# A change to a kernel

A Trainium2 kernel in raw Bass. Each change is traced through the code before it is run; then its result is given, and at the end why.

## The inputs

From the reference program:

~~~python
kernel_name = 'mk_gps_d1_gnn_r8_85a073'
~~~

The reference program's inputs, by name, type and shape:

~~~text
x: float32 [1250, 1024]
src: int32 [41250]
dst: int32 [41250]
L0_gnn_W: float32 [1024, 1024]
L0_gnn_b: float32 [1024]
L0_mix_Wq: float32 [1024, 1024]
L0_mix_bq: float32 [1024]
L0_mix_Wk: float32 [1024, 1024]
L0_mix_bk: float32 [1024]
L0_mix_Wv: float32 [1024, 1024]
L0_mix_bv: float32 [1024]
L0_mix_Wo: float32 [1024, 1024]
L0_mix_bo: float32 [1024]
L0_ffn_w1_w: float32 [512, 1024]
L0_ffn_w1_s: float32 [512]
L0_ffn_w2_w: float32 [512, 1024]
L0_ffn_w2_s: float32 [512]
L0_ffn_h1_w: float32 [512, 512]
L0_ffn_h1_s: float32 [512]
L0_ffn_h2_w: float32 [512, 512]
L0_ffn_h2_s: float32 [512]
L0_ffn_w3_w: float32 [1024, 512]
L0_ffn_w3_s: float32 [1024]
~~~

## The kernel

This version passes the check below. Parts that the changes do not touch are left out, as marked.

~~~python
from contextlib import ExitStack
import concourse.bass as bass
from concourse import mybir
F32 = mybir.dt.float32
F32R = mybir.dt.float32r
BF16 = mybir.dt.bfloat16
F16 = mybir.dt.float16
I32 = mybir.dt.int32
U16 = mybir.dt.uint16
I16 = mybir.dt.int16
ALU = mybir.AluOpType
ACT = mybir.ActivationFunctionType
AX = mybir.AxisListType
RMAX = bass.bass_isa.ReduceOp.max
P = 128
N = 1250
D = 1024
HID = 512
E = 41250
NT = -(-N // P)
KD = D // P
KH = HID // P
HALF = 512
NCH = -(-E // P)
ROWS_P, ROWS_T = 108, 3
NCH_PAD = 336
STATIC_CHUNKS = 6
EXTRA_CHUNKS = 2
EX_COL = 64
PAIRS = STATIC_CHUNKS // 2
OH_BUFS = 3
KEY_BUFS = 4
WIN = 16
WCOLS = WIN * NT
NWIN = NT * P // WIN
WPT = P // WIN
CHUNKS = [(0, 418), (418, 416), (834, 416)]
RING = 10
STAGE = 4
HI_ACT = 64
LO_POOL = 10
LO_DVE = 40
WO_BUFS = 4
PH_BUFS = 3
XR_BUFS = 3
EXACT_COUNT = 4096
LN_EPS = 1e-5
DEN_EPS = 1e-6
NEVER = 2000
BIG = 400.0
KV0, Q0, G0, M0, A0, B0, C0, D0, E0 = 0, 32, 48, 64, 72, 80, 88, 92, 96
NSLICE = 104
GATED = [(2 * s + f, c) for s in range(2) for c in range(3) for f in range(2)]
def rows(t):
    return min(P, N - t * P)
def units():
    u = [("kv", s, t) for s in range(4) for t in range(NT)]
    u += [("z", i) for i in range(2)]
    u += [("q", f, c) for f in range(KD) for c in range(3)]
    u += [("h", 0, t) for t in range(NT)]
    u += [("agg", 0, t) for t in range(NT)]
    u += [("h", 1, t) for t in range(NT)]
    u += [("m", 0, p) for p in range(KD)]
    u += [("agg", 1, t) for t in range(NT)]
    u += [("mix", 0, t) for t in range(2)]
    u += [("m", 1, p) for p in range(KD)]
    u += [("mix", 0, t) for t in range(2, NT)]
    u += [("mix", 1, t) for t in range(NT)]
    for f, c in GATED:
        u += [("a", f, c), ("b", f, c)]
    u += [("g1", f, c) for c in range(3) for f in range(KH)]
    u += [("g2", f, c) for c in range(3) for f in range(KH)]
    u += [("y", t, h) for t in range(NT) for h in range(2)]
    return {name: i for i, name in enumerate(u)}
UNIT = units()
NBANK = 3
SLAB_END = {KV0 + KD * s + KD - 1: UNIT["kv", s, NT - 1] for s in range(4)}
SLAB_END.update({Q0 + KD - 1: UNIT["q", 3, 2], Q0 + 2 * KD - 1: UNIT["q", 7, 2]})
SLAB_END.update({G0 + KD * (h + 1) - 1: UNIT["h", h, NT - 1] for h in range(2)})
SLAB_END.update({M0 + KD - 1: UNIT["mix", 0, NT - 1], A0 + KD - 1: UNIT["b", 1, 2], B0 + KD - 1: UNIT["b", 3, 2],
                 C0 + KH - 1: UNIT["g1", KH - 1, 2], D0 + KH - 1: UNIT["g2", KH - 1, 2]})
def windows_of(step):
    if 10 <= step < 40:
        g, j = divmod(step - 10, 3)
        return list(range(8 * g + 3 * j, 8 * g + min(3 * j + 3, 8)))
    return []
def sums_of(step):
    return step + 1 + (step + 1) // NT
def tile_ended(step):
    return [w // WPT for w in windows_of(step) if w % WPT == WPT - 1]
def build(nc, x, src_cols, dst_cols, dst_rows, wslices, wo, bkv, bq, gb, bo, scales, w3s, out):
    with ExitStack() as ctx:
        def sb(name, shape, dt, where=ctx):
            return where.enter_context(nc.sbuf_tensor(name, shape, dt))
        def sem(name):
            return ctx.enter_context(nc.semaphore(name))
        PS = ctx.enter_context(nc.psum_tensor("PS", [P, 8, 512], F32))
        act_t = sb("act_t", [P, 2, KD, N], F32R)
        ring = sb("ring", [P, RING, 2, 512], F32R)
        stage = sb("stage", [P, STAGE, 512], F32)
        ident = sb("ident", [P, P], F32)
        ones = sb("ones", [P, P], F32)
        st_blk = sb("st_blk", [P, KD, P], F32)
        dinv = sb("dinv", [P, NT], F32)
        deg = sb("deg", [P, 4, NT], F32)
        bq_sb = sb("bq_sb", [P, KD], F32)
        scl = sb("scl", [P, 4, KH], F32)
        stats = sb("stats", [P, 2, 12], F32)
        mv = sb("mv", [P, 2, 2], F32)
        ln = sb("ln", [P, 2, 6], F32)
        cmx = sb("cmx", [P, 16], F32)
        big_i = sb("big_i", [P, 1], I32)
        more_i = sb("more_i", [P, 1], I32)
        bounds = sb("bounds", [P, 2 * NWIN], I32)
        wo_sb = sb("wo_sb", [P, WO_BUFS, 512], F32)
        ph_in = sb("ph_in", [P, PH_BUFS, 418], F32)
        with ExitStack() as r2:
            oh_src = sb("oh_src", [P, OH_BUFS, PAIRS, P, 2], BF16, r2)
            oh_dst = sb("oh_dst", [P, OH_BUFS, PAIRS, WCOLS, 2], BF16, r2)
            iota_2 = sb("iota_2", [P, WCOLS, 2], I16, r2)
            kraw = sb("kraw", [P, KEY_BUFS, WPT, STATIC_CHUNKS, 2], F32, r2)
            key_off = sb("key_off", [P, NWIN, 2], I16, r2)
            ex_src = sb("ex_src", [P, EXTRA_CHUNKS, P], BF16, r2)
            ex_dst = sb("ex_dst", [P, EXTRA_CHUNKS, WCOLS], BF16, r2)
            ctile = sb("ctile", [P, 2, NT, P], U16, r2)
# ... lines 126 to 133 left out
            ksum = sb("ksum", [P, D], F32, r2)
            iota_c = sb("iota_c", [P, WCOLS], F16, r2)
            ident_u = sb("ident_u", [P, P], U16, r2)
            csum = sb("csum", [P, 2, P], F32, r2)
        with ExitStack() as r2:
            hs = sb("hs", [P, 2, NT, 512], F32R, r2)
        with ExitStack() as r2:
            m1 = sb("m1", [P, 2, KD, 512], F32R, r2)
        hid_t = sb("hid_t", [P, 2, KH, N], F32R)
        sb("pad2", [P, 2 * NT * 512 - 2 * KH * N], F32)
        with ExitStack() as r3:
            xrow = sb("xrow", [P, 2, D], F32, r3)
            xn = sb("xn", [P, 2, D], F32, r3)
            e_src = sb("e_src", [P, NCH_PAD], I32, r3)
            e_dst = sb("e_dst", [P, NCH_PAD], I32, r3)
            e_hi = sb("e_hi", [P, NCH_PAD], I32, r3)
            d_rows = sb("d_rows", [P, ROWS_T, P], I32, r3)
            d_rng = sb("d_rng", [P, 2, ROWS_T], F32, r3)
            d_id = sb("d_id", [P, 2, ROWS_T], F32, r3)
            thr = sb("thr", [P, NWIN], F32, r3)
            score = sb("score", [P, 2, NWIN, ROWS_T], F32, r3)
            smax = sb("smax", [P, 2 * NWIN], F32, r3)
            sall = sb("sall", [P, 2 * NWIN], F32, r3)
            iota_i = sb("iota_i", [P, WCOLS], I32, r3)
            kvb = sb("kvb", [P, 2, 512], F32, r3)
        with ExitStack() as r3:
            zblk = sb("zblk", [P, KD, P], F32, r3)
            qmin = sb("qmin", [P, 2, 418], F32, r3)
            qexp = sb("qexp", [P, 2, 418], F32, r3)
            qrel = sb("qrel", [P, 2, 418], F32, r3)
            rec = sb("rec", [P, 2, 418], F32, r3)
            phiq = sb("phiq", [P, 2, N], F32, r3)
        with ExitStack() as r3:
            ctu = sb("ctu", [P, 2, NT, P], U16, r3)
            cf = sb("cf", [P, 2, NT, P], F32R, r3)
            clo = sb("clo", [P, NT, P], F32R, r3)
            xh = sb("xh", [P, 2, 512], F32, r3)
            gt = sb("gt", [P, 512], F32, r3)
            gb_sb = sb("gb_sb", [P, 2, 512], F32, r3)
        xr = sb("xr", [P, XR_BUFS, D], F32)
        xn2 = sb("xn2", [P, 2, D], F32)
        sil = sb("sil", [P, 2, 418], F32)
        hb = sb("hb", [P, 2, 418], F32)
        w3s_sb = sb("w3s_sb", [P, D], F32)
        phin_d = nc.dram_tensor("phin_d", [KD, P, N], F32, kind="Internal").ap()
        ct_d = nc.dram_tensor("ct_d", [NT, P, NT * P], U16, kind="Internal").ap()
        x1_d = nc.dram_tensor("x1_d", [N, D], F32, kind="Internal").ap()
        x2_d = nc.dram_tensor("x2_d", [N, D], F32, kind="Internal").ap()
        acc_full = sem("acc_full")
        acc_free = [sem(f"acc_free{b}") for b in range(NBANK)]
        stage_in = [sem(f"stage_in{i}") for i in range(STAGE)]
        w_hi = sem("w_hi")
        w_ready = sem("w_ready")
        w_used = sem("w_used")
        consts = sem("consts")
        edges_in = sem("edges_in")
        small_in = sem("small_in")
        x_in = [sem(f"x_in{i}") for i in range(2)]
        kvb_in = [sem(f"kvb_in{i}") for i in range(2)]
        var_ready = sem("var_ready")
        std_ready = sem("std_ready")
        rstd_ready = sem("rstd_ready")
        xn_ready = sem("xn_ready")
        tr_done = sem("tr_done")
        tr_hi = sem("tr_hi")
        tr_lo = sem("tr_lo")
        score_ready = sem("score_ready")
        bounds_max = sem("bounds_max")
        bounds_ready = sem("bounds_ready")
        keys_ready = sem("keys_ready")
        keys_got = [sem(f"keys_got{i}") for i in range(NT)]
        kcur_ready = sem("kcur_ready")
        kmin_ready = sem("kmin_ready")
        kexp_ready = sem("kexp_ready")
        phik_ready = sem("phik_ready")
        ksum_ready = sem("ksum_ready")
        s_done = sem("s_done")
        st_ready = sem("st_ready")
        z_cleared = sem("z_cleared")
        onehot = sem("onehot")
        adj_done = sem("adj_done")
        cnt_ready = sem("cnt_ready")
        ct_ready = sem("ct_ready")
        csum_ready = sem("csum_ready")
        deg_done = sem("deg_done")
        ct_stored = [sem(f"ct_stored{i}") for i in range(2)]
        ex_ready = sem("ex_ready")
        ex_used = sem("ex_used")
        ex_added = sem("ex_added")
        qmin_ready = sem("qmin_ready")
        qact_ready = sem("qact_ready")
        phiq_ready = sem("phiq_ready")
        den_done = sem("den_done")
        den_read = sem("den_read")
        phin_ready = sem("phin_ready")
        phin_stored = [sem(f"phin_stored{i}") for i in range(2)]
        root_deg = sem("root_deg")
        deg_copied = sem("deg_copied")
        dinv_ready = sem("dinv_ready")
        cmx_ready = sem("cmx_ready")
        cmx_all = sem("cmx_all")
        big_ready = sem("big_ready")
        hs_hi = sem("hs_hi")
        hs_lo = sem("hs_lo")
        ctu_in = [sem(f"ctu_in{i}") for i in range(2)]
        cf_ready = sem("cf_ready")
        clo_ready = sem("clo_ready")
        gb_in = sem("gb_in")
        xh_in = [sem(f"xh_in{i}") for i in range(2)]
        x1_ready = sem("x1_ready")
        x1_stored = [sem(f"x1_stored{i}") for i in range(2)]
        wo_in = [sem(f"wo_in{i}") for i in range(WO_BUFS)]
        m_hi = sem("m_hi")
        ph_loaded = [sem(f"ph_loaded{i}") for i in range(PH_BUFS)]
        ph_hi = sem("ph_hi")
        ph_lo = sem("ph_lo")
        xr_in = [sem(f"xr_in{i}") for i in range(2 * NT)]
        x2_stored = [sem(f"x2_stored{i}") for i in range(2)]
        x2h_stored = [sem(f"x2h_stored{i}") for i in range(2)]
        w3s_in = sem("w3s_in")
        hid_hi = sem("hid_hi")
        hid_lo = sem("hid_lo")
        g_hi = sem("g_hi")
        g_lo = sem("g_lo")
        y_in = [sem(f"y_in{i}") for i in range(XR_BUFS)]
        y_ready = sem("y_ready")
        y_stored = [sem(f"y_stored{i}") for i in range(XR_BUFS)]
        dve_chain = sem("dve_chain")
        pool_chain = sem("pool_chain")
        def bank(i):
            return i % NBANK
        def wait_read(eng, i):
            eng.wait_ge(acc_free[bank(i)], i // NBANK + 1)
        def wait_full(eng, i):
            eng.wait_ge(acc_full, i + 1)
        def slice_ready(k):
            return k + 1 if k < M0 else k + 1 - KD
        def wait_released(eng, k):
            if k in SLAB_END:
                wait_full(eng, SLAB_END[k])
            else:
                eng.wait_ge(w_used, k + 1 - sum(e < k for e in SLAB_END))
        def slot(k):
            return k % RING
        slices = list(range(M0)) + list(range(A0, NSLICE))
        def weight_hi(eng, copy, n):
            k = slices[n]
            eng.wait_ge(stage_in[n % STAGE], 16 * (n // STAGE + 1))
            if k >= RING:
                wait_released(eng, k - RING)
            copy(ring[:, slot(k), 0, :], stage[:, n % STAGE, :]).then_inc(w_hi, 1)
        def weight_lo(eng, n):
            k = slices[n]
            eng.wait_ge(w_hi, n + 1)
            if n:
                eng.wait_ge(w_ready, n)
            eng.tensor_tensor(ring[:, slot(k), 1, :], stage[:, n % STAGE, :],
                              ring[:, slot(k), 0, :].bitcast(F32), ALU.subtract).then_inc(w_ready, 1)
        def xrows(d, t):
            return d[t * P:t * P + rows(t), :]
        block = ctx.enter_context(nc.Block())
        @block.sync
        def _(sp):
            sp.dma_start(xrow[:, 0, :], xrows(x, 0)).then_inc(x_in[0], 16)
            sp.dma_start(xrow[:, 1, :], xrows(x, 1)).then_inc(x_in[1], 16)
            sp.dma_start(e_src[:], src_cols).then_inc(edges_in, 16)
            sp.dma_start(e_dst[:], dst_cols).then_inc(edges_in, 16)
            sp.dma_start(d_rows[0:ROWS_P], dst_rows).then_inc(edges_in, 16)
            for s in range(2):
                sp.dma_start(kvb[:, s, :], bkv[s:s + 1, :].to_broadcast([P, 512])).then_inc(kvb_in[s], 16)
            sp.dma_start(bq_sb[:], bq).then_inc(small_in, 16)
            sp.dma_start(scl[:], scales).then_inc(small_in, 16)
            for t in range(2, NT):
                sp.wait_ge(xn_ready, t - 1)
                sp.dma_start(xrow[0:rows(t), t % 2, :], xrows(x, t)).then_inc(x_in[t % 2], 16)
            def kvb_load(s):
                sp.wait_ge(s_done, (NT + 1) * (s - 1))
                sp.dma_start(kvb[:, s % 2, :], bkv[s:s + 1, :].to_broadcast([P, 512])).then_inc(kvb_in[s % 2], 16)
            def phin_store(f):
                sp.wait_ge(phin_ready, 3 * (f + 1))
                sp.dma_start(phin_d[f], phiq[:, f % 2, :]).then_inc(phin_stored[f % 2], 16)
            def keys_load(dt):
                if dt == 0:
                    sp.wait_ge(bounds_ready, 1)
                    sp.wait_ge(keys_ready, 1)
                if dt >= KEY_BUFS:
                    sp.wait_ge(kcur_ready, dt - KEY_BUFS + 1)
                for j in range(WPT):
                    w = WPT * dt + j
                    first = sp.value_load(bounds[0:1, w:w + 1], min_val=0, max_val=NCH)
                    sp.dma_start(kraw[:, dt % KEY_BUFS, j], keys[:, bass.ds(first, STATIC_CHUNKS), :]).then_inc(keys_got[dt], 16)
            for dt in range(KEY_BUFS):
                keys_load(dt)
            for step in range(64):
                if step in (NT + 1, 2 * NT + 1):
                    kvb_load(step // NT + 1)
                for dt in (tile_ended(step - 1) if step >= 1 else []):
                    sp.wait_ge(ct_ready, dt + 1)
                    sp.dma_start(ct_d[dt], ctile[:, dt % 2].rearrange("p a b -> p (a b)")).then_inc(ct_stored[dt % 2], 16)
# ... lines 333 to 340 left out
            def ctu_load(i):
                if i >= 2:
                    sp.wait_ge(clo_ready, i - 1)
                sp.dma_start(ctu[:, i % 2].rearrange("p a b -> p (a b)"), ct_d[i % NT]).then_inc(ctu_in[i % 2], 16)
            def xh_load(i):
                half, t = divmod(i, NT)
                if i >= 2:
                    sp.wait_ge(x1_stored[i % 2], 16 * (i // 2))
                sp.dma_start(xh[0:rows(t), i % 2, :],
                             x[t * P:t * P + rows(t), half * 512:half * 512 + 512]).then_inc(xh_in[i % 2], 16)
            def gb_load(half):
                if half:
                    sp.wait_ge(x1_ready, NT)
                cols = slice(half * 512, half * 512 + 512)
                sp.dma_start(gb_sb[:, 0, :], gb[:, cols].to_broadcast([P, 512])).then_inc(gb_in, 16)
                sp.dma_start(gb_sb[:, 1, :], bo[:, cols].to_broadcast([P, 512])).then_inc(gb_in, 16)
            def wo_load(i):
                half, p = divmod(i, KD)
                if i >= WO_BUFS:
                    wait_full(sp, UNIT["m", (i - WO_BUFS) // KD, (i - WO_BUFS) % KD])
                sp.dma_start(wo_sb[:, i % WO_BUFS, :], wo[p, :, half * 512:half * 512 + 512]).then_inc(wo_in[i % WO_BUFS], 16)
            def ph_load(i):
                if i >= PH_BUFS:
                    sp.wait_ge(ph_lo, i - PH_BUFS + 1)
                f, c = divmod(i, 3)
                o, n = CHUNKS[c]
                sp.dma_start(ph_in[:, i % PH_BUFS, 0:n], phin_d[f, :, o:o + n]).then_inc(ph_loaded[i % PH_BUFS], 16)
# ... lines 368 to 395 left out
            def xr_load(i):
                half, t = divmod(i, NT)
                b = i % XR_BUFS
                if i >= XR_BUFS:
                    j = i - XR_BUFS
                    if j < NT:
                        sp.wait_ge(x2h_stored[j % 2], 16 * (j // 2 + 1))
                    else:
                        sp.wait_ge(x2_stored[j % 2], 16 * ((j - NT) // 2 + 1))
                        sp.wait_ge(xn_ready, NT + j - NT + 1)
                if half == 0:
                    sp.dma_start(xr[0:rows(t), b, 0:512], x1_d[t * P:t * P + rows(t), 0:512]).then_inc(xr_in[i], 16)
                else:
                    sp.wait_ge(x2h_stored[t % 2], 16 * (t // 2 + 1))
                    sp.dma_start(xr[0:rows(t), b, 0:512], x2_d[t * P:t * P + rows(t), 0:512]).then_inc(xr_in[i], 16)
# ... lines 411 to 413 left out
            for i in range(2 * NT):
# ... lines 415 to 420 left out
                sp.dma_start(x2_d[t * P:t * P + rows(t), cols], xr[0:rows(t), i % XR_BUFS, cols]).then_inc(
                    (x2_stored if half else x2h_stored)[i % 2], 16)
                if i + XR_BUFS < 2 * NT:
                    xr_load(i + XR_BUFS)
            def y_load(t):
                if t >= XR_BUFS:
                    sp.wait_ge(y_stored[t % XR_BUFS], 16 * (t // XR_BUFS))
                sp.dma_start(xr[0:rows(t), t % XR_BUFS, :], xrows(x2_d, t)).then_inc(y_in[t % XR_BUFS], 16)
# ... lines 429 to 438 left out
            for b in range(XR_BUFS):
                sp.wait_ge(y_stored[b], 16 * len(range(b, NT, XR_BUFS)))
        @block.gpsimd
        def _(pool):
            chain = [0]
            def link(ins):
                chain[0] += 1
                ins.then_inc(pool_chain, 1)
                pool.wait_ge(pool_chain, chain[0])
            def load(n):
                pool.dma_start(stage[:, n % STAGE, :], wslices[n]).then_inc(stage_in[n % STAGE], 16)
            for n in range(STAGE):
                load(n)
            link(nc.gpsimd.memset(ident[:], 0.0))
            nc.gpsimd.affine_select(out=ident[:], in_=ident[:], compare_op=ALU.not_equal, fill=1.0, base=0,
                                    pattern=[[-1, P]], channel_multiplier=1).then_inc(consts, 1)
            def weights(n):
                if n >= HI_ACT:
                    weight_hi(pool, nc.gpsimd.tensor_copy, n)
                if n < LO_POOL or n >= LO_DVE:
                    weight_lo(nc.gpsimd, n)
                if n + STAGE < len(slices):
                    pool.wait_ge(w_ready, n + 1)
                    load(n + STAGE)
            for n in range(8):
                weights(n)
            nc.gpsimd.memset(ones[:], 1.0).then_inc(consts, 1)
            nc.gpsimd.memset(st_blk[:], 0.0).then_inc(consts, 1)
            nc.gpsimd.iota(iota_i[:], [[1, WCOLS]], base=0, channel_multiplier=0).then_inc(consts, 1)
            nc.gpsimd.iota(d_id[:, 0, :], [[1, ROWS_T]], base=1, channel_multiplier=ROWS_T,
                           allow_small_or_imprecise_dtypes=True).then_inc(consts, 1)
            nc.gpsimd.iota(d_id[:, 1, :], [[-1, ROWS_T]], base=int(BIG), channel_multiplier=-ROWS_T,
                           allow_small_or_imprecise_dtypes=True).then_inc(consts, 1)
            nc.gpsimd.iota(thr[:], [[WIN, NWIN]], base=0, channel_multiplier=0,
                           allow_small_or_imprecise_dtypes=True).then_inc(consts, 1)
            pool.wait_ge(score_ready, 1)
            nc.gpsimd.partition_all_reduce(sall[:], smax[:], P, RMAX).then_inc(bounds_max, 1)
            for n in range(8, 42):
                weights(n)
            pool.wait_ge(cmx_ready, 1)
            nc.gpsimd.partition_all_reduce(cmx[:, 12:13], cmx[:, 11:12], P, RMAX).then_inc(cmx_all, 1)
            for n in range(42, len(slices)):
                weights(n)
        @block.scalar
        def _(act):
            def ln_root(i):
                act.wait_ge(var_ready, i + 1)
                nc.scalar.activation(ln[0:rows(i % NT), i % 2, 1:2], ln[0:rows(i % NT), i % 2, 0:1],
                                     ACT.Sqrt).then_inc(std_ready, 1)
            def ln_apply(i):
                t = i % NT
                r = rows(t)
                act.wait_ge(rstd_ready, i + 1)
                if i >= 2:
                    act.wait_ge(tr_done, 2 * (i - 1))
                if i < NT:
                    to, of = xn[0:r, i % 2, :], xrow[0:r, i % 2, :]
                else:
                    to, of = xn2[0:r, i % 2, :], xr[0:r, i % XR_BUFS, :]
                nc.scalar.activation(to, of, ACT.Identity, bias=ln[0:r, i % 2, 5:6],
                                     scale=ln[0:r, i % 2, 4:5]).then_inc(xn_ready, 1)
            def transposed_hi(i):
                t = i % NT
                for g in range(2):
                    act.wait_ge(tr_done, 2 * i + g + 1)
                    nc.scalar.activation(
                        act_t[:, 0, 4 * g:4 * g + 4, t * P:t * P + rows(t)],
                        PS[:, 5 + g, :].rearrange("p (a b) -> p a b", a=4)[:, :, 0:rows(t)],
                        ACT.Copy).then_inc(tr_hi, 1)
            def adj_out(w):
                dt, j = divmod(w, WPT)
                act.wait_ge(adj_done, w + 1)
                if j == 0 and dt >= 2:
                    act.wait_ge(ct_stored[dt % 2], 16 * (dt // 2))
                    act.wait_ge(csum_ready, dt - 1)
                nc.scalar.activation(
                    ctile[:, dt % 2, :, j * WIN:(j + 1) * WIN],
                    PS[:, 5 + w % 2, 0:WCOLS].rearrange("p (a b) -> p b a", a=WIN),
                    ACT.Copy).then_inc(cnt_ready, 1)
            def hi(n):
                weight_hi(act, lambda o, i: nc.scalar.activation(o, i, ACT.Copy), n)
# ... lines 520 to 531 left out
            for step in range(40):
# ... lines 533 to 538 left out
                if step % NT == NT - 1:
                    for n in range(step // NT * KD + 10, step // NT * KD + 16):
                        hi(n)
                counted = windows_of(step - 1) if step else []
                for w in counted[:1]:
                    adj_out(w)
# ... lines 545 to 547 left out
                if step >= 2:
                    act.wait_ge(s_done, sums_of(step - 2))
                nc.scalar.activation(vt[0:r, step % 2, :], PS[0:r, bank(u), 256:512],
                                     ACT.Copy).then_inc(acc_free[bank(u)], 1)
                for w in counted[1:]:
                    adj_out(w)
# ... lines 554 to 564 left out
            for i in range(2):
                u = UNIT["z", i]
                wait_full(act, u)
                act.wait_ge(z_cleared, 1)
                z_ps = PS[:, bank(u), :].rearrange("p (a b) -> p a b", a=4)
                nc.scalar.activation(zblk[0:64, 4 * i:4 * i + 4, 0:64], z_ps[0:64, :, 0:64], ACT.Copy)
                nc.scalar.activation(zblk[64:P, 4 * i:4 * i + 4, 64:P], z_ps[64:P, :, 64:P],
                                     ACT.Copy).then_inc(acc_free[bank(u)], 1)
            act.wait_ge(deg_copied, 1)
            nc.scalar.activation(deg[:, 1, :], deg[:, 0, :], ACT.Sqrt).then_inc(root_deg, 1)
            act.wait_ge(small_in, 32)
            for i in range(24):
# ... lines 577 to 585 left out
                nc.scalar.activation(qexp[:, i % 2, 0:n], qmin[:, i % 2, 0:n], ACT.Exp).then_inc(qact_ready, 1)
                nc.scalar.activation(qrel[:, i % 2, 0:n], PS[:, bank(u), 0:n], ACT.Relu,
                                     bias=bq_sb[:, f:f + 1]).then_inc(acc_free[bank(u)], 1)
                if i % 12 == 11:
                    for k in range(48 + 8 * (i // 12), 50 + 8 * (i // 12)):
                        hi(k)
            def h_out(half, t):
                u = UNIT["h", half, t]
                wait_full(act, u)
                if half:
                    wait_full(act, UNIT["agg", 0, NT - 1])
                nc.scalar.activation(hs[0:rows(t), 0, t, :], PS[0:rows(t), bank(u), :], ACT.Copy,
                                     scale=dinv[0:rows(t), t:t + 1]).then_inc(hs_hi, 1)
            def cf_out(i):
                act.wait_ge(ctu_in[i % 2], 16 * (i // 2 + 1))
                if i >= 2:
                    wait_full(act, UNIT["agg", (i - 2) // NT, (i - 2) % NT])
                nc.scalar.activation(cf[:, i % 2], ctu[:, i % 2], ACT.Copy).then_inc(cf_ready, 1)
            act.wait_ge(dinv_ready, 1)
# ... lines 605 to 619 left out
            def m_out(half, p):
                u = UNIT["m", half, p]
                wait_full(act, u)
                to = m1[:, 0, p, :] if half else ring[:, slot(M0 + p), 0, :]
                nc.scalar.activation(to, PS[:, bank(u), :], ACT.Copy).then_inc(m_hi, 1)
            wait_full(act, UNIT["h", 1, NT - 1])
            for p in range(KD):
                m_out(0, p)
            def ph_split(i):
                f, c = divmod(i, 3)
                o, n = CHUNKS[c]
                act.wait_ge(ph_loaded[i % PH_BUFS], 16 * (i // PH_BUFS + 1))
                nc.scalar.activation(act_t[:, 0, f, o:o + n], ph_in[:, i % PH_BUFS, 0:n], ACT.Copy).then_inc(ph_hi, 1)
            for t in range(NT):
                for i in range(3 * t, min(3 * t + 3, 3 * KD)):
                    ph_split(i)
                if t + 2 < NT:
                    cf_out(NT + t + 2)
            wait_full(act, UNIT["agg", 1, NT - 1])
            for p in range(KD):
                m_out(1, p)
# ... lines 641 to 645 left out
            for i, (f, c) in enumerate(GATED):
# ... lines 647 to 649 left out
                if i >= 2:
                    wait_read(act, UNIT["b", *GATED[i - 2]])
                nc.scalar.activation(sil[:, i % 2, 0:n], PS[:, bank(u), 0:n], ACT.Silu,
                                     scale=scl[:, 0, f:f + 1]).then_inc(acc_free[bank(u)], 1)
                if i == 0:
                    transposed_hi(2 * NT - 1)
                wait_read(act, UNIT["b", f, c])
                nc.scalar.activation(hid_t[:, 0, f, o:o + n], hb[:, i % 2, 0:n], ACT.Copy).then_inc(hid_hi, 1)
            for g in range(2):
                for i in range(12):
# ... lines 660 to 666 left out
                    if j >= 2:
                        act.wait_ge(g_lo, j - 1)
                    nc.scalar.activation(hb[:, i % 2, 0:n], PS[:, bank(u), 0:n], ACT.Gelu,
                                         scale=scl[:, 2 + g, f:f + 1]).then_inc(acc_free[bank(u)], 1)
                    wait_read(act, u)
                    to = hid_t if g else act_t
                    nc.scalar.activation(to[:, 0, f, o:o + n], hb[:, i % 2, 0:n], ACT.Copy).then_inc(g_hi, 1)
        @block.vector
        def _(dve):
            chain = [0]
            def link(ins):
                chain[0] += 1
                ins.then_inc(dve_chain, 1)
                dve.wait_ge(dve_chain, chain[0])
            def ln_stats(i):
                t = i % NT
                r = rows(t)
                src = xrow[0:r, i % 2, :] if i < NT else xr[0:r, i % XR_BUFS, :]
                for g in range(2):
                    link(dve.bn_stats(stats[0:r, i % 2, 6 * g:6 * g + 6], src[:, 512 * g:512 * g + 512]))
                link(dve.bn_aggr(mv[0:r, i % 2, :], stats[0:r, i % 2, :]))
                dve.tensor_scalar(ln[0:r, i % 2, 0:1], mv[0:r, i % 2, 1:2], LN_EPS, None,
                                  ALU.add).then_inc(var_ready, 1)
            def newton(v, root, y, tmp, tmp2, last):
                link(dve.reciprocal(y, root))
                link(dve.tensor_tensor(tmp, y, y, ALU.mult))
                link(dve.tensor_tensor(tmp2, tmp, v, ALU.mult))
                link(dve.tensor_scalar(tmp, tmp2, -0.5, 1.5, ALU.mult, ALU.add))
                return dve.tensor_tensor(last, y, tmp, ALU.mult)
            def ln_finish(i):
                r = rows(i % NT)
                c = [ln[0:r, i % 2, j:j + 1] for j in range(6)]
                dve.wait_ge(std_ready, i + 1)
                dve.wait_ge(var_ready, i + 1)
                link(newton(c[0], c[1], c[2], c[3], c[5], c[4]))
                dve.scalar_tensor_tensor(c[5], mv[0:r, i % 2, 0:1], -1.0, c[4], ALU.mult, ALU.mult).then_inc(rstd_ready, 1)
            def transposed_lo(i):
                t = i % NT
                for g in range(2):
                    dve.wait_ge(tr_hi, 2 * i + g + 1)
                    o = slice(t * P, t * P + rows(t))
                    dve.tensor_tensor(act_t[:, 1, 4 * g:4 * g + 4, o],
                                      PS[:, 5 + g, :].rearrange("p (a b) -> p a b", a=4)[:, :, 0:rows(t)],
                                      act_t[:, 0, 4 * g:4 * g + 4, o].bitcast(F32), ALU.subtract).then_inc(tr_lo, 1)
# ... lines 711 to 736 left out
            def edge_bounds():
                dve.wait_ge(bounds_max, 1)
                link(dve.tensor_scalar(smax[:, 0:NWIN], sall[:, 0:NWIN], -1.0, BIG, ALU.mult, ALU.add))
                link(dve.tensor_scalar(smax[:, 0:NWIN], smax[:, 0:NWIN], float(NCH), None, ALU.min))
                link(dve.tensor_copy(bounds[:, 0:NWIN], smax[:, 0:NWIN]))
                link(dve.tensor_copy(bounds[:, NWIN:], sall[:, NWIN:]))
                link(dve.tensor_tensor(smax[:, 0:NWIN], sall[:, NWIN:], smax[:, 0:NWIN], ALU.subtract))
                link(dve.tensor_reduce(cmx[:, 14:15], smax[:, 0:NWIN], AX.X, ALU.max))
                dve.tensor_scalar(more_i[:], cmx[:, 14:15], 0.0, None, ALU.max).then_inc(bounds_ready, 1)
            def first_chunk(w):
                return dve.value_load(bounds[0:1, w:w + 1], min_val=0, max_val=NCH)
            def end_chunk(w):
                return dve.value_load(bounds[0:1, NWIN + w:NWIN + w + 1], min_val=0, max_val=NCH + 1)
            trips = dve.alloc_register("extra_trips")
            dve.reg_mov(trips, 0)
            def group_keys(dt):
                dve.wait_ge(keys_got[dt], 16 * WPT)
                dve.tensor_tensor(kcur[:, dt % 2], kraw[:, dt % KEY_BUFS].rearrange("p w c k -> p w k c"),
                                  key_off[:, WPT * dt:WPT * (dt + 1), :].unsqueeze(3).to_broadcast([P, WPT, 2, STATIC_CHUNKS]),
                                  ALU.add).then_inc(kcur_ready, 1)
                dve.wait_ge(kcur_ready, dt + 1)
            def window(w):
# ... lines 759 to 764 left out
                def pairs(k, n):
                    return k.rearrange("p (a b) -> p a b", b=2).unsqueeze(2).to_broadcast([P, PAIRS, n, 2])
                def count(n):
                    return iota_2[:, 0:n, :].unsqueeze(1).to_broadcast([P, PAIRS, n, 2])
                dve.tensor_tensor(oh_src[:, b], count(P), pairs(kcur[:, dt % 2, j, 0], P), ALU.is_equal)
                dve.tensor_tensor(oh_dst[:, b], count(WCOLS), pairs(kcur[:, dt % 2, j, 1], WCOLS),
                                  ALU.is_equal).then_inc(onehot, 1)
            def extra_counts(dt, more):
# ... lines 773 to 812 left out
            for step in range(40):
# ... lines 814 to 828 left out
                dve.wait_ge(kvb_in[s % 2], 16 * (s // 2 + 1))
                link(dve.tensor_tensor(kb[0:r, b, :], PS[0:r, bank(u), 0:256], kvb[0:r, s % 2, 0:256], ALU.add))
                dve.tensor_scalar(kmin[0:r, b, :], kb[0:r, b, :], 0.0, None, ALU.min).then_inc(kmin_ready, 1)
                if step == 10:
# ... lines 833 to 843 left out
                if t == 0:
                    dve.tensor_copy(z, phik[0:r, b, :]).then_inc(ksum_ready, 1)
                else:
                    dve.tensor_tensor(z, z, phik[0:r, b, :], ALU.add).then_inc(ksum_ready, 1)
                for w in windows_of(step)[1:]:
                    window(w)
                for dt in (tile_ended(step - 1) if step >= 1 else []):
                    count_tile(dt, dve_more)
                dve.wait_ge(ksum_ready, step + 1)
# ... lines 853 to 869 left out
            link(dve.tensor_copy(deg[:, 0, 0:NT - 1], PS[:, 7, 0:NT - 1]))
            dve.tensor_copy(deg[0:last, 0, NT - 1:NT], PS[0:last, 7, NT - 1:NT]).then_inc(deg_copied, 1)
            dve.wait_ge(root_deg, 1)
            newton(deg[:, 0, :], deg[:, 1, :], deg[:, 2, :], deg[:, 3, :], deg[:, 1, :], dinv[:]).then_inc(dinv_ready, 1)
            dve.wait_ge(dinv_ready, 1)
            dve.wait_ge(small_in, 32)
            def q_out(i):
# ... lines 877 to 879 left out
                wait_full(dve, u)
                dve.tensor_scalar(qmin[:, i % 2, 0:n], PS[:, bank(u), 0:n], bq_sb[:, f:f + 1], 0.0,
                                  ALU.add, ALU.min).then_inc(qmin_ready, 1)
                dve.wait_ge(qact_ready, i + 1)
# ... lines 884 to 888 left out
            def den_out(i):
                f, c = divmod(i, 3)
                o, n = CHUNKS[c]
                dve.wait_ge(den_done, i + 1)
                dve.tensor_scalar(rec[:, i % 2, 0:n], PS[:, 3 + i % 2, 0:n], DEN_EPS, None, ALU.add).then_inc(den_read, 1)
                dve.wait_ge(den_read, i + 1)
                link(dve.reciprocal(rec[:, i % 2, 0:n], rec[:, i % 2, 0:n]))
                dve.tensor_tensor(phiq[:, f % 2, o:o + n], phiq[:, f % 2, o:o + n], rec[:, i % 2, 0:n],
                                  ALU.mult).then_inc(phin_ready, 1)
# ... lines 898 to 903 left out
            def h_lo(half, t):
                r = rows(t)
                u = UNIT["h", half, t]
                dve.wait_ge(hs_hi, NT * half + t + 1)
                dve.scalar_tensor_tensor(hs[0:r, 1, t, :], PS[0:r, bank(u), :], dinv[0:r, t:t + 1],
                                         hs[0:r, 0, t, :].bitcast(F32), ALU.mult, ALU.subtract).then_inc(acc_free[bank(u)], 1)
            def c_lo(i):
                dve.wait_ge(cf_ready, i + 1)
                if i >= 1:
                    wait_full(dve, UNIT["agg", (i - 1) // NT, (i - 1) % NT])
                dve.tensor_tensor(clo[:], ctu[:, i % 2], cf[:, i % 2].bitcast(F32), ALU.subtract).then_inc(clo_ready, 1)
            def agg_out(i):
                half, t = divmod(i, NT)
                r = rows(t)
                u = UNIT["agg", half, t]
                wait_full(dve, u)
                dve.wait_ge(gb_in, 32 * (half + 1))
                dve.wait_ge(xh_in[i % 2], 16 * (i // 2 + 1))
                a = xh[0:r, i % 2, :]
                dve.scalar_tensor_tensor(gt[0:r, :], PS[0:r, bank(u), :], dinv[0:r, t:t + 1], gb_sb[0:r, 0, :],
                                         ALU.mult, ALU.add).then_inc(acc_free[bank(u)], 1)
                wait_read(dve, u)
                link(dve.scalar_tensor_tensor(a, gt[0:r, :], 0.0, a, ALU.max, ALU.add))
# ... lines 927 to 937 left out
            def m_lo(half, p):
                u = UNIT["m", half, p]
                dve.wait_ge(m_hi, KD * half + p + 1)
                if half:
                    to, hi = m1[:, 1, p, :], m1[:, 0, p, :]
                else:
                    to, hi = ring[:, slot(M0 + p), 1, :], ring[:, slot(M0 + p), 0, :]
                dve.tensor_tensor(to, PS[:, bank(u), :], hi.bitcast(F32), ALU.subtract).then_inc(acc_free[bank(u)], 1)
            for p in range(KD):
                m_lo(0, p)
            for t in range(NT):
                for i in range(3 * t, min(3 * t + 3, 3 * KD)):
# ... lines 950 to 952 left out
                    dve.tensor_tensor(act_t[:, 1, f, o:o + n], ph_in[:, i % PH_BUFS, 0:n],
                                      act_t[:, 0, f, o:o + n].bitcast(F32), ALU.subtract).then_inc(ph_lo, 1)
                agg_out(NT + t)
                if t + 1 < NT:
                    c_lo(NT + t + 1)
            def mix_out(i):
                half, t = divmod(i, NT)
                r = rows(t)
                u = UNIT["mix", half, t]
                wait_full(dve, u)
                dve.wait_ge(xr_in[i], 32 if half else 16)
                a = xr[0:r, i % XR_BUFS, 512 * half:512 * half + 512]
                dve.tensor_tensor(a, PS[0:r, bank(u), :], a, ALU.add).then_inc(acc_free[bank(u)], 1)
                wait_read(dve, u)
            for t in range(NT):
                if t == 2:
                    for p in range(KD):
                        m_lo(1, p)
                mix_out(t)
            for t in range(NT):
                mix_out(NT + t)
                ln_stats(NT + t)
                if 1 <= t < NT - 1:
                    transposed_lo(NT + t - 1)
                ln_finish(NT + t)
            transposed_lo(2 * NT - 2)
            transposed_lo(2 * NT - 1)
            for i, (f, c) in enumerate(GATED):
                o, n = CHUNKS[c]
                ua, ub = UNIT["a", f, c], UNIT["b", f, c]
                wait_read(dve, ua)
                wait_full(dve, ub)
                dve.scalar_tensor_tensor(hb[:, i % 2, 0:n], PS[:, bank(ub), 0:n], scl[:, 1, f:f + 1],
                                         sil[:, i % 2, 0:n], ALU.mult, ALU.mult).then_inc(acc_free[bank(ub)], 1)
                dve.wait_ge(hid_hi, i + 1)
                dve.tensor_tensor(hid_t[:, 1, f, o:o + n], hb[:, i % 2, 0:n], hid_t[:, 0, f, o:o + n].bitcast(F32),
                                  ALU.subtract).then_inc(hid_lo, 1)
            for j in range(24):
                g, i = divmod(j, 12)
                c, f = divmod(i, KH)
                o, n = CHUNKS[c]
                u = UNIT[("g1", "g2")[g], f, c]
                to = hid_t if g else act_t
                dve.wait_ge(g_hi, j + 1)
                dve.tensor_tensor(to[:, 1, f, o:o + n], hb[:, i % 2, 0:n], to[:, 0, f, o:o + n].bitcast(F32),
                                  ALU.subtract).then_inc(g_lo, 1)
            dve.wait_ge(w3s_in, 16)
            for t in range(NT):
                r = rows(t)
                dve.wait_ge(y_in[t % XR_BUFS], 16 * (t // XR_BUFS + 1))
                for h in range(2):
                    u = UNIT["y", t, h]
                    wait_full(dve, u)
                    o = slice(512 * h, 512 * h + 512)
                    dve.tensor_tensor(xn2[0:r, h, 0:512], PS[0:r, bank(u), :], w3s_sb[0:r, o], ALU.mult).then_inc(acc_free[bank(u)], 1)
                    wait_read(dve, u)
                    dve.tensor_tensor(xr[0:r, t % XR_BUFS, o], xr[0:r, t % XR_BUFS, o], xn2[0:r, h, 0:512],
                                      ALU.add).then_inc(y_ready, 1)
        @block.tensor
        def _(pe):
            def open_unit(u):
                if u >= NBANK:
                    pe.wait_ge(acc_free[bank(u)], u // NBANK)
                return bank(u)
            def transpose_tile(i):
                t = i % NT
                r = rows(t)
                src = xn if i < NT else xn2
                pe.wait_ge(xn_ready, i + 1)
                if i >= 1:
                    pe.wait_ge(tr_lo, 2 * i)
                for g in range(2):
                    for j in range(4):
                        e = 4 * g + j
                        ins = pe.transpose(PS[:, 5 + g, j * P:j * P + r], src[0:r, i % 2, e * P:(e + 1) * P],
                                           ident[0:r, 0:r])
                    ins.then_inc(tr_done, 1)
            def node_rows(hl, k, t):
                return act_t[:, hl, k, t * P:t * P + rows(t)]
            def gemm_rows(u, t, k0, first, last):
                b = open_unit(u)
                out_ap = PS[0:rows(t), b, :]
                for k in range(KD):
                    if first:
                        pe.wait_ge(w_ready, slice_ready(k0 + k))
                    pe.matmul(out_ap, node_rows(0, k, t), ring[:, slot(k0 + k), 0, :], start=(k == 0), stop=False)
                    pe.matmul(out_ap, node_rows(1, k, t), ring[:, slot(k0 + k), 0, :], start=False, stop=False)
                    ins = pe.matmul(out_ap, node_rows(0, k, t), ring[:, slot(k0 + k), 1, :], start=False, stop=(k == KD - 1))
                    if last and k < KD - 1:
                        ins.then_inc(w_used, 1)
                ins.then_inc(acc_full, 1)
            def kv_sum(step):
                s, t = divmod(step, NT)
                r = rows(t)
                pe.wait_ge(phik_ready, step + 1)
                wait_read(pe, UNIT["kv", s, t])
                for p in range(2):
                    o = 256 * (s % 2) + P * p
                    ins = pe.matmul(PS[:, 3 + s // 2, o:o + P], vt[0:r, step % 2, P * p:P * (p + 1)],
                                    phik[0:r, step % 2, P * p:P * (p + 1)], start=(t == 0 and p == 0),
                                    stop=False, skip_group_check=True)
                ins.then_inc(s_done, 1)
                if t == NT - 1:
                    pe.wait_ge(ksum_ready, step + 1)
                    pe.wait_ge(kvb_in[s % 2], 16 * (s // 2 + 1))
                    for p in range(2):
                        o = 256 * (s % 2) + P * p
                        ins = pe.matmul(PS[:, 3 + s // 2, o:o + P], kvb[:, s % 2, 256 + P * p:256 + P * (p + 1)],
                                        ksum[:, 256 * s + P * p:256 * s + P * (p + 1)], start=False,
                                        stop=True, skip_group_check=True)
                    ins.then_inc(s_done, 1)
            trips = pe.alloc_register("extra_trips_pe")
            pe.reg_mov(trips, 0)
            def window(w):
                b = 5 + w % 2
                o = w % OH_BUFS
                pe.wait_ge(onehot, w + 1)
                if w >= 2:
                    pe.wait_ge(cnt_ready, w - 1)
                for j in range(STATIC_CHUNKS):
                    ins = pe.matmul(PS[:, b, 0:WCOLS], oh_src[:, o, j // 2, :, j % 2], oh_dst[:, o, j // 2, :, j % 2],
                                    start=(j == 0), stop=(j == STATIC_CHUNKS - 1))
                ins.then_inc(adj_done, 1)
# ... lines 1076 to 1088 left out
            def degree(dt, more):
                extra_counts(dt, more)
                pe.wait_ge(csum_ready, dt + 1)
                pe.matmul(PS[0:rows(dt), 7, dt:dt + 1], csum[:, dt % 2, 0:rows(dt)], ones[:, 0:1],
                          start=True, stop=True).then_inc(deg_done, 1)
# ... lines 1094 to 1096 left out
            for step in range(40):
# ... lines 1098 to 1105 left out
                gemm_rows(UNIT["kv", s, t], t, KV0 + KD * s, t == 0, t == NT - 1)
                counted = windows_of(step - 1) if step >= 1 else []
                for w in counted[:2]:
                    window(w)
                if step >= 1:
                    kv_sum(step - 1)
                for w in counted[2:]:
                    window(w)
                for dt in (tile_ended(step - 2) if step >= 2 else []):
                    degree(dt, pe_more)
            for w in windows_of(39):
# ... lines 1117 to 1145 left out
            def denominator(i):
                f, c = divmod(i, 3)
                o, n = CHUNKS[c]
                for j in range(2):
                    wait_read(pe, UNIT["z", j])
                pe.wait_ge(st_ready, 2)
                pe.wait_ge(phiq_ready, i + 1)
                if i >= 2:
                    pe.wait_ge(den_read, i - 1)
                pe.matmul(PS[:, 3 + i % 2, 0:n], zblk[:, f, :], phiq[:, f % 2, o:o + n],
                          start=True, stop=True).then_inc(den_done, 1)
# ... lines 1157 to 1163 left out
            for half in range(2):
                for t in range(NT):
                    u = UNIT["h", half, t]
                    gemm_rows(u, t, G0 + KD * half, t == 0, t == NT - 1)
                    if half == 0 and t < 3:
                        denominator(21 + t)
                if half:
                    for p in range(KD):
                        u = UNIT["m", 0, p]
                        b = open_unit(u)
                        pe.wait_ge(st_ready, 2)
                        pe.wait_ge(wo_in[p % WO_BUFS], 16 * (p // WO_BUFS + 1))
                        pe.matmul(PS[:, b, :], st_blk[:, p, :], wo_sb[:, p % WO_BUFS, :], start=True, stop=True).then_inc(acc_full, 1)
                else:
                    pe.wait_ge(big_ready, 1)
                    pe_big = pe.value_load(big_i[0:1, 0:1], min_val=0, max_val=2 * E)
                for t in range(NT):
                    i = NT * half + t
                    u = UNIT["agg", half, t]
                    b = open_unit(u)
                    out_ap = PS[0:rows(t), b, :]
                    pe.wait_ge(cf_ready, i + 1)
                    if t == 0:
                        for j in range(NT):
                            wait_read(pe, UNIT["h", half, j])
                    for st in range(NT):
                        lhs = cf[0:rows(st), i % 2, st, 0:rows(t)]
                        pe.matmul(out_ap, lhs, hs[0:rows(st), 0, st, :], start=(st == 0), stop=False)
                        if st < NT - 1:
                            pe.matmul(out_ap, lhs, hs[0:rows(st), 1, st, :], start=False, stop=False)
                    with pe.If(pe_big > EXACT_COUNT):
                        pe.wait_ge(clo_ready, i + 1)
                        for st in range(NT):
                            for hl in range(2):
                                pe.matmul(out_ap, clo[0:rows(st), st, 0:rows(t)], hs[0:rows(st), hl, st, :],
                                          start=False, stop=False)
                    st = NT - 1
                    pe.matmul(out_ap, cf[0:rows(st), i % 2, st, 0:rows(t)], hs[0:rows(st), 1, st, :],
                              start=False, stop=True).then_inc(acc_full, 1)
            def mix(half, t):
                u = UNIT["mix", half, t]
                b = open_unit(u)
                out_ap = PS[0:rows(t), b, :]
                for k in range(KD):
                    m = [m1[:, hl, k, :] if half else ring[:, slot(M0 + k), hl, :] for hl in range(2)]
                    pe.matmul(out_ap, node_rows(0, k, t), m[0], start=(k == 0), stop=False)
                    pe.matmul(out_ap, node_rows(1, k, t), m[0], start=False, stop=False)
                    ins = pe.matmul(out_ap, node_rows(0, k, t), m[1], start=False, stop=(k == KD - 1))
                    if half == 0 and t == NT - 1 and k < KD - 1:
                        ins.then_inc(w_used, 1)
                ins.then_inc(acc_full, 1)
            pe.wait_ge(ph_lo, 2 * KD)
            for p in range(KD):
                wait_read(pe, UNIT["m", 0, p])
            for t in range(NT):
                if t == 2:
                    for p in range(KD):
                        u = UNIT["m", 1, p]
                        b = open_unit(u)
                        i = KD + p
                        pe.wait_ge(wo_in[i % WO_BUFS], 16 * (i // WO_BUFS + 1))
                        pe.matmul(PS[:, b, :], st_blk[:, p, :], wo_sb[:, i % WO_BUFS, :], start=True, stop=True).then_inc(acc_full, 1)
                mix(0, t)
            for p in range(KD):
                wait_read(pe, UNIT["m", 1, p])
            for t in range(NT):
                mix(1, t)
                if t >= 1:
                    transpose_tile(NT + t - 1)
            for i, (f, c) in enumerate(GATED):
                k0 = A0 if f < 2 else B0
                o, n = CHUNKS[c]
                pe.wait_ge(tr_lo, 2 * NT + 2 * (-(-(o + n) // P)))
                gemm_cols(UNIT["a", f, c], f % 2, c, k0, KD, act_t, f % 2 == 0 and c == 0, False)
                if i == 0:
                    transpose_tile(2 * NT - 1)
                gemm_cols(UNIT["b", f, c], 2 + f % 2, c, k0, KD, act_t, False, f % 2 == 1 and c == 2)
            for g in range(2):
                for c in range(3):
                    if g == 0:
                        pe.wait_ge(hid_lo, 6 + 2 * (c + 1))
                    else:
                        pe.wait_ge(g_lo, KH * (c + 1))
                    for f in range(KH):
                        gemm_cols(UNIT[("g1", "g2")[g], f, c], f, c, (C0, D0)[g], KH, act_t if g else hid_t,
                                  c == 0 and f == 0, c == 2 and f == KH - 1)
            pe.wait_ge(g_lo, 24)
            for t in range(NT):
                for h in range(2):
                    u = UNIT["y", t, h]
                    b = open_unit(u)
                    out_ap = PS[0:rows(t), b, :]
                    for k in range(KH):
                        s = slot(E0 + KH * h + k)
                        if t == 0:
                            pe.wait_ge(w_ready, slice_ready(E0 + KH * h + k))
                        lhs = [hid_t[:, hl, k, t * P:t * P + rows(t)] for hl in range(2)]
                        pe.matmul(out_ap, lhs[0], ring[:, s, 0, :], start=(k == 0), stop=False)
                        pe.matmul(out_ap, lhs[1], ring[:, s, 0, :], start=False, stop=False)
                        ins = pe.matmul(out_ap, lhs[0], ring[:, s, 1, :], start=False, stop=(k == KH - 1))
                    ins.then_inc(acc_full, 1)
_OUT = ((N, D), "float32")
def kernel(**inputs):
# ... lines 1267 to 1299 left out
    for name, v in a.items():
        v = np.ascontiguousarray(v)
        arrays[f"in_{name}_dram"] = v
        args.append(nc.dram_tensor(f"in_{name}_dram", v.shape, mybir.dt.from_np(v.dtype), kind="ExternalInput").ap())
    args.append(nc.dram_tensor("out_0_dram", _OUT[0], F32, kind="ExternalOutput").ap())
    build(nc, *args)
    r = _run(nc, [arrays], core_ids=[0])
    return r.results[0]["out_0_dram"]
~~~

## The check

Each version is built for the chip and then run in the instruction-level simulator with its race detector on. The run must end, and the outputs must be finite and agree with the reference within bounds. A version can fail by a data race, a semaphore race, a deadlock, NaN or inf, wrong values, a read of memory that it has not written, or a refusal by the build. The simulator fills memory that was never written with NaN and refuses most reads of bytes that still belong to an earlier tile.

## Change 1, to the kernel above

~~~diff
--- before.py
+++ after.py
@@ -73,7 +73,11 @@
     u += [("y", t, h) for t in range(NT) for h in range(2)]
     return {name: i for i, name in enumerate(u)}
 UNIT = units()
-NBANK = 3
+LATE = UNIT["agg", 0, 0]
+EARLY_BANKS = (0, 1, 2)
+LATE_BANKS = (0, 1, 2, 3, 4, 7)
+BANKS = [EARLY_BANKS[u % 3] if u < LATE else LATE_BANKS[(u - LATE) % 6] for u in range(len(UNIT))]
+USES = [BANKS[:u].count(BANKS[u]) for u in range(len(UNIT))]
 SLAB_END = {KV0 + KD * s + KD - 1: UNIT["kv", s, NT - 1] for s in range(4)}
 SLAB_END.update({Q0 + KD - 1: UNIT["q", 3, 2], Q0 + 2 * KD - 1: UNIT["q", 7, 2]})
 SLAB_END.update({G0 + KD * (h + 1) - 1: UNIT["h", h, NT - 1] for h in range(2)})
@@ -180,7 +184,7 @@
         x1_d = nc.dram_tensor("x1_d", [N, D], F32, kind="Internal").ap()
         x2_d = nc.dram_tensor("x2_d", [N, D], F32, kind="Internal").ap()
         acc_full = sem("acc_full")
-        acc_free = [sem(f"acc_free{b}") for b in range(NBANK)]
+        acc_free = {b: sem(f"acc_free{b}") for b in LATE_BANKS}
         stage_in = [sem(f"stage_in{i}") for i in range(STAGE)]
         w_hi = sem("w_hi")
         w_ready = sem("w_ready")
@@ -261,9 +265,9 @@
         dve_chain = sem("dve_chain")
         pool_chain = sem("pool_chain")
         def bank(i):
-            return i % NBANK
+            return BANKS[i]
         def wait_read(eng, i):
-            eng.wait_ge(acc_free[bank(i)], i // NBANK + 1)
+            eng.wait_ge(acc_free[bank(i)], USES[i] + 1)
         def wait_full(eng, i):
             eng.wait_ge(acc_full, i + 1)
         def slice_ready(k):
@@ -1011,8 +1015,11 @@
         @block.tensor
         def _(pe):
             def open_unit(u):
-                if u >= NBANK:
-                    pe.wait_ge(acc_free[bank(u)], u // NBANK)
+                if USES[u]:
+                    pe.wait_ge(acc_free[bank(u)], USES[u])
+                elif u >= LATE:
+                    pe.wait_ge(den_read, 24)
+                    pe.wait_ge(deg_copied, 1)
                 return bank(u)
             def transpose_tile(i):
                 t = i % NT
~~~

### Trace

1. Hunks in order.
   - Module level: `NBANK` goes. `LATE`, `EARLY_BANKS`, `LATE_BANKS`, `BANKS` and `USES` arrive, mapping units to PSUM banks 0, 1, 2 and, from `LATE`, to 0, 1, 2, 3, 4, 7.
   - `acc_free`: a list of 3 becomes a dict of 6 semaphores keyed by bank.
   - `bank(i)` returns `BANKS[i]`; `wait_read` waits for `USES[i] + 1`.
   - `open_unit`: waits for `USES[u]` releases, or, on a bank's first late use, for `den_read` 24 and `deg_copied` 1.

2. Unit numbers: kv 0-39, z 40-41, q 42-65, h0 66-75, agg0 76-85, h1 86-95, m0 96-103, agg1 104-113, mix0 (t 0, 1) 114-115, m1 116-123, mix0 (rest) 124-131, mix1 132-141, gated 142-165, g1 166-177, g2 178-189, y 190-209. So `LATE` is 76. For u < 76, `BANKS[u]` is u % 3 and `USES[u]` is u // 3, the same values as before.

3. The seam. Unit 75 sits on bank 0 with `USES` 25. Unit 76 takes bank 0 with `USES` 26, since units 0, 3, ..., 75 are 26 units; `open_unit(76)` waits for 26, which is the release of 75. Unit 77 takes bank 1 with 25 releases (last is 73), and unit 78 takes bank 2 with 25 (last is 74). Does waiting on 75 create a cycle that 73 did not? PE already runs `for j in range(NT): wait_read(pe, UNIT["h", half, j])` at t == 0 before the first agg matmul, which includes unit 75. No new dependency.

4. First uses: 79 on bank 3, 80 on bank 4, 81 on bank 7, each with `USES` 0 and u >= 76. The key set of `acc_free` matches. Unit 82 returns to bank 0 with `USES` 27, and unit 85 takes bank 3 with `USES` 1. The last unit, 209, has (209-76) % 6 = 1, bank 1. No key is missing.

5. Who held banks 3 and 4? `kv_sum` accumulates in `PS[:, 3 + s // 2, ...]`, and `denominator(i)` writes `PS[:, 3 + i % 2, 0:n]` after `pe.wait_ge(st_ready, 2)`. The denominators are read once, by `dve.tensor_scalar(rec..., PS[:, 3 + i % 2...]).then_inc(den_read, 1)`. There are 24; 21, 22 and 23 are issued after h(0,0), h(0,1), h(0,2), well before unit 79. `den_read >= 24` therefore means every read of both banks completed. Reaching 24 is possible: DVE needs only `den_done` and earlier work, none of it after unit 75. The late part of the bank 3/4 history is closed.

6. Bank 7 holds the degree columns, `PS[0:rows(dt), 7, dt:dt + 1]`. They are read by two copies, the first under `link`, the second incrementing `deg_copied`. Its value 1 covers both. ACT waits on `deg_copied` earlier for the square root, so the increment does not depend on agg. `extra_counts` is partly left out; its place is before the degree copy in both the PE and DVE programs. Banks 5 and 6 keep windows and transposes and are not in `LATE_BANKS`.

7. Stale bits on the new banks: agg starts with `start=(st == 0)`, which by the Trainium skill's PSUM page clears the 2 KiB bank for the quadrants written. A later unit on bank 3 of any kind (gemm, mix, m, y) also starts with a start flag; `gemm_cols` is left out but its unit is written from scratch in either version. Old groups on these banks are finished, so no open group loses its bits.

8. Counting per bank: can `wait_read` pass early or mix increments? Each unit has one release. A unit on a bank opens only once `USES[u]` releases have arrived, so its own release is number `USES[u] + 1`. For h1, unit 86 is on bank 4 ((86-76) % 6 = 4) with `USES` 1, unit 92 also bank 4 with 2. PE waits for 3 on 92, and only that release can supply it. ACT and DVE both increment some banks, yet every pair is chained through the PE open.

9. Bank conflicts: in the gated part a(0) is unit 142, bank 0; b(0) 143, bank 1; a(1) 144, bank 2; b(1) 145, bank 3. ACT reads one and DVE another, never one bank at once. For h and m, DVE reads after `hs_hi` or `m_hi` and performs the release, so ACT's read is over.

10. PE may now run six units ahead. Which buffers leaned on three?
   - `hs`: `h_out(1, t)` waits for agg(0, 9) full; agg reads wait for all ten h releases.
   - `cf`: waits for agg i-2 full. `clo`: agg i-1 full. `ctu`: `clo_ready`.
   - Ring slots 4-9, 0, 1 for m0: ACT waits for h(1, 9) full; mix waits for every m0 release. `wo_sb`: m full.
   - `m1` over the bytes of `hs`: `wait_full(act, UNIT["agg", 1, NT - 1])`, and mix1 waits for all m1 releases.
   - `act_t` rewritten in mix1: tile t-1 is transposed after mix(1, t), and the copy waits for `tr_done`.
   - `gt`, `xr`, `xn2` in y: `wait_read(dve, u)` right after the write, with the exact count.
   None of these is a lag argument.

11. `hb` at the turn to g1. PE needs only `hid_lo` 8 for c = 0, so could ACT's Gelu for j = 0 overwrite `hb[0]` while DVE reads it for gated i = 10? ACT has passed `wait_read` of b for i = 11, an op behind the `hid_lo` increment of i = 10 in DVE's strict FIFO, so its release covers the earlier op's reading. For j = 1, `hb[1]` against the read of i = 11: the old rule for unit 167 waited for unit 164, an ACT release, which never covered that read. Unit 166 waited for 163, likewise earlier. So whatever orders it is not the bank wait, and it lies in the left-out lines before the Gelu; the change removes nothing there. From j = 2, `g_lo` j-1 covers.

12. `sil`: ACT waits for the release of b(i-2), unit 139 + 2i, by exact count; DVE's reading of `sil` ends with that release. In g1/g2, `act_t` and `hid_t` are rewritten only after all PE readers, which precede in PE order and MATMULs complete in order.

13. Deadlock in the late part: unit u needs u-6 released, an earlier unit than u-3, so the wait is looser. At the m1 block (116-123) the predecessors are 110-117; DVE does `mix_out` 0 and 1, then `m_lo(1, ...)`, the PE order. Semaphores rise by 3, to roughly 135.

14. Weighing: no printed line fails. The riskiest new access is the first agg matmul into banks 3, 4 and 7, closed by `pe.wait_ge(den_read, 24)` and `pe.wait_ge(deg_copied, 1)`. What remains is a hidden lag dependence or a hidden use of a bank in the left-out lines. The forecast is a pass.

Verdict before the run: it passes the check (chance of passing: 90 in 100).

### Result

The version failed with a data race.

~~~text
RaceCondition: Single-core race (core 0)
READ(act_t) without proper synchronization with prior op WRITE(act_t) which is DVE instruction #825, but this READ is only synchronized with DVE instructions through #824.
Prior Instruction I-10834 : DVE TensorTensor wait:S[ph_hi]>=22 out=[dt.float32r@act_t_set+18750:[[20000, 128], [1, 418]]] in=[dt.float32@ph_in_set:[[1254, 128], [1, 418]], dt.float32@act_t_set+8750:[[20000, 128], [1, 418]]] op=AluOpType.subtract  update:S[ph_lo]++1
Current Instruction I-18713 :  PE Matmult out=[dt.float32@PS_set+1024:[[4096, 128], [1, 512]]] in=[dt.float32r@ring_set+1024:[[10240, 128], [1, 512]], dt.float32r@act_t_set+18750:[[20000, 128], [1, 128]]] start_tensor_calc=False stop_tensor_calc=False tile_size=(128, 128) tile_position=(0, 0) 
~~~

## Trying a fix

The message pairs the DVE write with `wait:S[ph_hi]>=22`, so i = 21, f = 7, c = 0, at lo offset 10000 + 7 * 1250 = 18750, with a PE matmul reading that address. This read of the first node tile is in `mix(0, 0)`. Before it PE waits only for `ph_lo` 2 * KD = 16, but 3 * KD = 24 splits fill `act_t`. DVE writes splits 21 to 23 before `agg_out(NT + 7)`, unit 111. Formerly unit 114 opened on bank 0 after unit 111's release, which covered them. The new `BANKS` make it wait for unit 108, `agg(1, 4)`, which covers only splits through 14. PE needs all 24 splits once before the first mix; the existing wait is the place, leaving the banks alone. Other printed late buffers have their own waits.

~~~diff
--- before.py
+++ after.py
@@ -1220,5 +1220,5 @@
                         ins.then_inc(w_used, 1)
                 ins.then_inc(acc_full, 1)
-            pe.wait_ge(ph_lo, 2 * KD)
+            pe.wait_ge(ph_lo, 3 * KD)
             for p in range(KD):
                 wait_read(pe, UNIT["m", 0, p])
~~~

`ph_lo` reaches 24 only after every low part is written, and each low part follows its high part through `ph_hi`, so both operands are complete. PE has issued all `agg(1, t)` units by then, so DVE can reach the last split without a later matmul; no deadlock should arise. The remaining risk is a second lost three-bank dependence, mainly in left-out lines on `xr` or the Gelu stage. The visible late waits hold, so a pass is likely. Chance of passing: 88 in 100.

The patched version passed the check.

The run confirms that waiting for all 24 splits cures the fault with the bank mapping kept; the patched version was not run on a chip. "PE needs all 24 splits once before the first mix" overstates it: `mix(0, 0)` reads through split 21, and later tiles need 22 and 23. Unit 111's release covered all 24 before the change, so none of the original version's overlap is lost.

## Why change 1 failed

The rule comes from the message and the code: every write that a read on another engine needs must be ordered before it, by the wait's own count or by another wait that the reader has passed. Before the change, the bank release awaited by `open_unit(114)` supplied those that `pe.wait_ge(ph_lo, 2 * KD)` left out. The Trainium skill's overview says engines synchronize only through semaphores and calls unsynced access a real hazard. A chip could therefore use stale low halves; whether its timing would do so is not run.

The trace in hindsight. Step 10 failed. It listed buffers that might have leaned on three banks, treated `act_t` only as "rewritten in mix1", and closed with "None of these is a lag argument". No step visited the `act_t` writes from `ph_in`, or the `ph_lo` wait before the first mix. Comparing the items written with the count awaited would have shown eight items relying on something else, and comparing the old and new predecessors of unit 114 would have shown that cover being lost.

Step 13 called the wait "looser" only as a point against deadlock; the same looseness was the fault. Step 14 then put the remaining risk in lines left out and found that no printed line fails, though the fault stood in printed ones; the patched version changes just one of them. The unit, bank and use counts of steps 2 to 4 and 8 recount correctly.

To carry over. When a change loosens a buffer wait, as a deeper PSUM bank rotation does, compare each use's old and new predecessor, and check every explicit wait whose count is below the total of increments its reads need: the old release may have supplied the missing ones, and another wait must then still cover them.
